# A change to a kernel

A Trainium2 kernel in raw Bass. Each change is traced through the code before it is run; then its result is given, and at the end why.

## The inputs

The reference program's inputs, by name, type and shape:

~~~text
x: float32 [2, 256, 512]
ctx_4096: float32 [2, 512, 512]
L0_attn_norm_w: float32 [512]
L0_attn_in_proj_w: float32 [18560, 512]
L0_attn_conv_w: float32 [10240, 4]
L0_attn_conv_b: float32 [10240]
L0_attn_dt_bias: float32 [128]
L0_attn_A_log: float32 [128]
L0_attn_Dp: float32 [128]
L0_attn_gnorm_w: float32 [8192]
L0_attn_out_proj_w: float32 [512, 8192]
L0_xattn_x1_scale: float32 [1]
L0_xattn_x1_zp: float32 [1]
L0_xattn_x2_scale: float32 [1]
L0_xattn_x2_zp: float32 [1]
L0_ffn_up: float32 [16, 32, 128]
L0_ffn_down: float32 [16, 128, 32]
L0_ffn_perm: int32 [512]
~~~

## The kernel

This version passes the check below. Parts that the changes do not touch are left out, as marked.

~~~python
from contextlib import ExitStack
import concourse.bass as bass
from concourse import mybir
F32 = mybir.dt.float32
F32R = mybir.dt.float32r
BF16 = mybir.dt.bfloat16
I32 = mybir.dt.int32
ALU = mybir.AluOpType
ACT = mybir.ActivationFunctionType
P = 128
BATCH, SEQ, D = 2, 256, 512
TOK = BATCH * SEQ
TT = TOK // P
DK = D // P
GROUPS, HEADS, HD = 8, 128, 64
# ... lines 16 to 18 left out
CT = GC // P
STEPS = GROUPS * CT
TAPS = 4
PAR = TAPS + 1
NIN = 2 + 2 * CT
# ... lines 24 to 28 left out
W_RING, RAW_RING = 6, 6
WO_RING, RAWO_RING = 4, 2
E_RING = 4
# ... lines 32 to 37 stand in the diff
    if isinstance(value, int) and value <= 0:
        return
    eng.wait_ge(sem, value)
def is_first(n):
    return isinstance(n, int) and n == 0
def is_last(n):
    return isinstance(n, int) and n == GROUPS - 1
# ... lines 45 to 83 left out
def lagged(n, t, lag):
    return (n, t - lag) if t >= lag else (n - 1, t - lag + CT)
def decoder_layer(nc, x, ctx_in, w_in, w_dt, w_out, conv_first, conv_par, norm_w, dt_bias, a_log, d_skip,
                  gnorm, quant, up, down, perm, perm_by_part, out):
    acs_dram = nc.dram_tensor("acs_rows", [HEADS, 3, BATCH, P], F32, kind="Internal").ap()
    with ExitStack() as ctx:
        def sb(name, shape, dt=F32):
            return ctx.enter_context(nc.sbuf_tensor(name, shape, dt))
        def psum(name, shape):
            return ctx.enter_context(nc.psum_tensor(name, shape, F32))
        def sem(name):
            return ctx.enter_context(nc.semaphore(name))
        res = sb("res", [P, TT, D])
        h_hi = sb("h_hi", [P, DK, TOK], F32R)
        h_lo = sb("h_lo", [P, DK, TOK], F32R)
        raw = sb("raw", [P, RAW_RING, DK * P])
        w_hi = sb("w_hi", [P, W_RING, DK * P], F32R)
        w_lo = sb("w_lo", [P, W_RING, DK * P], F32R)
        rawo = sb("rawo", [P, RAWO_RING, D])
        wo_hi = sb("wo_hi", [P, WO_RING, D], F32R)
        wo_lo = sb("wo_lo", [P, WO_RING, D], F32R)
        hid = sb("hid", [P, 4, TOK])
        gate = sb("gate", [P, 4, TOK])
        bc = sb("bc", [P, 2, TOK])
# ... lines 108 to 119 left out
        ones = sb("ones", [P, 1])
# ... lines 121 to 136 left out
        mv = sb("mv", [P, TT, 2])
        rstd = sb("rstd", [P, TT])
# ... lines 139 to 141 left out
        qs = sb("qs", [P, 4])
        qd = sb("qd", [P, 8])
        qa = sb("qa", [P, TT])
        qb = sb("qb", [P, TT])
        rowq = sb("rowq", [P, TT])
        ones_b = sb("ones_b", [P, P], BF16)
        perm_row = sb("perm_row", [P, D])
        iota_row = sb("iota_row", [P, D])
        perm_col_i = sb("perm_col_i", [P, DK], I32)
# ... lines 151 to 156 stand in the diff
        ps_y = psum("ps_y", [P, 512])
        ps_t = psum("ps_t", [P, 512])
        s_x = [sem(f"x_loaded{t}") for t in range(TT)]
# ... lines 160 to 164 left out
        s_ctx = [sem(f"context_loaded{i}") for i in range(2)]
        s_hi = sem("w_hi_done")
        s_lo = sem("w_lo_done")
        s_ohi = sem("wo_hi_done")
        s_olo = sem("wo_lo_done")
        s_in = sem("in_ready")
# ... lines 171 to 195 left out
        s_ou = sem("wo_used")
        s_oin = sem("out_half_ready")
        s_of = sem("out_added")
# ... lines 199 to 219 left out
        s_dtw = sem("dt_weights_split")
        s_perm = sem("perm_loaded")
        s_pk = sem("perm_kept")
# ... lines 223 to 236 stand in the diff
        s_x1 = sem("norm_scaled")
        s_q1 = sem("norm_quantised")
# ... lines 239 to 244 stand in the diff
        s_px = sem("row_terms_added")
        s_f = sem("features")
        s_ft = sem("features_turned")
        s_fhi = sem("features_hi")
        s_flo = sem("features_lo")
        s_p = sem("features_permuted")
        s_phi = sem("permuted_hi")
        s_plo = sem("permuted_lo")
        s_up = sem("up_ready")
        s_gl = sem("gelu_done")
# ... lines 255 to 257 left out
        s_store = sem("out_tile_ready")
        s_out = sem("out_stored")
        e_flat = e[:, :, :, :, :, :].rearrange("p s h k b i -> p (s h k b i)").rearrange("p (a n) -> p a n", n=TOK)
        v = gate
        u_in = e_flat[:, 0:TT, :]
        sp_e, sp_w, sp_v, sp_a = (gate[:, i, :] for i in range(4))
        sp_c, sp_l = e_flat[:, 4, :], e_flat[:, 5, :]
        dt_h, acs = z[:, 0, :], z[:, 1, :]
        one_row, sp_r, r1 = sq[:, :], sqsum[:, :], e_flat[:, 6, :]
        perm_row_i = perm_row[:, :].bitcast(I32)
        wdt_raw = rawo[:, 0, :]
# ... lines 269 to 290 stand in the diff
            if tile[0] == "B0":
                return 16
            return (NIN // RAW_RING * 16) * place(n, tile)[0] + 16 * (ring_index(n, tile) // RAW_RING + 1)
# ... lines 294 to 308 left out
        def _(sp):
            def load_in(n, tile):
                j = tile_index(n, tile)
                wait(sp, s_lo, j - RAW_RING + 1)
                sp.dma_start(raw[:, w_slot(n, tile), :], w_in[bass.ds(j, 1), :, :].rearrange("a p c -> (a p) c"))\
                  .then_inc(s_raw[w_slot(n, tile)], 16)
            for t in range(TT):
                sp.dma_start(res[:, t, :], x[t * P:(t + 1) * P, :]).then_inc(s_x[t], 16)
            sp.dma_start(wdt_raw, w_dt).then_inc(s_wdt, 16)
# ... lines 318 to 321 left out
            for dst, src in loads:
                sp.dma_start(dst, src).then_inc(s_par, 16)
            def load_out(m, q):
                wait(sp, s_olo, CT * m + q - RAWO_RING + 1)
                sp.dma_start(rawo[:, q % RAWO_RING, :], w_out[bass.ds(CT * m + q, 1), :, :]
                             .rearrange("a p c -> (a p) c")).then_inc(s_rawo[q % RAWO_RING], 16)
            def load_rows(m, q):
                u = CT * m + q
                wait(sp, s_y, u - E_RING + 1)
# ... lines 331 to 333 left out
            def load_context(c):
                wait(sp, s_q2, c - 1)
                sp.dma_start(craw[:, c % 2, :], ctx_in[c // DK, (c % DK) * P:(c % DK + 1) * P, :])\
                  .then_inc(s_ctx[c % 2], 16)
            def store_acs():
                sp.wait_ge(s_dtv, 3)
                for k in range(3):
                    sp.dma_start(acs_dram[:, k, :, :], acs.rearrange("p (b c i) -> p c b i", b=BATCH, c=2)
                                 [:, min(k, 1), :, :]).then_inc(s_acs, 16)
                sp.wait_ge(s_acs, 16 * 3)
                sp.wait_ge(s_res, TT)
            def step(n, t):
                if t + 1 < CT and not (is_first(n) and t < 3):
                    load_rows(n, t + 1)
                if t + 1 == CT and not is_last(n):
# ... lines 349 to 356 stand in the diff
                    load_out(0, 1)
                if is_first(n) and t == 2:
                    store_acs()
                    for q in range(E_RING):
                        load_rows(0, q)
# ... lines 362 to 367 stand in the diff
                step(0, t)
            with sp.Fori(1, GROUPS - 1) as n:
                for t in range(CT):
                    step(n, t)
            sp.dma_start(perm_row_i, perm.partition_broadcast(P)).then_inc(s_perm, 16)
            sp.dma_start(perm_col_i[:, :], perm_by_part).then_inc(s_perm, 16)
# ... lines 374 to 388 stand in the diff
            pool.wait_ge(s_pp, 3)
            pool.affine_select(out=ident[:, :], in_=ident[:, :], compare_op=ALU.not_equal, fill=1.0, base=0,
# ... lines 391 to 396 left out
            pool.iota(iota_row[:, :], [[1, D]], base=0, channel_multiplier=0,
                      allow_small_or_imprecise_dtypes=True).then_inc(s_iota, 1)
            pool.iota(dcol[:, :], [[P, DK]], base=0, channel_multiplier=1,
                      allow_small_or_imprecise_dtypes=True).then_inc(s_iota, 1)
# ... lines 401 to 403 left out
            pool.tensor_tensor(wo_lo[:, dt_slot, :], wdt_raw, wo_hi[:, dt_slot, :].bitcast(F32),
                               ALU.subtract).then_inc(s_dtw, 1)
            def split(j, slot):
                pool.wait_ge(s_hi, j + 1)
                wait(pool, s_in, j - W_RING + 1)
                pool.tensor_tensor(w_lo[:, slot, :], raw[:, slot, :], w_hi[:, slot, :].bitcast(F32),
                                   ALU.subtract).then_inc(s_lo, 1)
            def split_in(n, tile):
                split(tile_index(n, tile), w_slot(n, tile))
            def split_out(m, q):
                u = CT * m + q
                pool.wait_ge(s_ohi, u + 1)
                wait(pool, s_ou, u - WO_RING + 1)
                pool.tensor_tensor(wo_lo[:, q % WO_RING, :], rawo[:, q % RAWO_RING, :],
                                   wo_hi[:, q % WO_RING, :].bitcast(F32), ALU.subtract).then_inc(s_olo, 1)
# ... lines 419 to 445 left out
            def step(n, t):
                tiles = following(n, t)
                lead = is_first(n) and t < 4
# ... lines 449 to 489 left out
            last_m = GROUPS - 1
            decays_off(last_m, CT - 2)
            add_square(last_m, CT - 3)
            split_out(last_m, CT - 2)
# ... lines 494 to 509 stand in the diff
                act.wait_ge(s_raw[slot], loaded)
                wait(act, s_in, j - W_RING + 1)
                act.activation(w_hi[:, slot, :], raw[:, slot, :], ACT.Copy).then_inc(s_hi, 1)
            def cast_in(n, tile):
                cast(tile_index(n, tile), w_slot(n, tile), raw_count(n, tile))
            def cast_out(m, q):
                act.wait_ge(s_rawo[q % RAWO_RING], (CT // RAWO_RING * 16) * m + 16 * (q // RAWO_RING + 1))
                wait(act, s_ou, CT * m + q - WO_RING + 1)
                act.activation(wo_hi[:, q % WO_RING, :], rawo[:, q % RAWO_RING, :], ACT.Copy).then_inc(s_ohi, 1)
            def tap0(n, tile):
                act.wait_ge(s_in, tile_index(n, tile) + 1)
                if tile == ("h", 0):
                    act.wait_ge(s_curc, n + 1)
                if tile[0] == "h":
                    wait(act, s_z1, CT * n + tile[1] - 3)
                else:
                    act.wait_ge(s_sc, 2 * n + 2)
                at = param_slot(tile) * PAR
                act.activation(conv_dst(tile), in_bank(n, tile), ACT.Identity, scale=curc[:, at + 3:at + 4],
                               bias=curc[:, at + 4:at + 5]).then_inc(s_tap0, 1)
            def tanh_of(c, order, dst):
                act.wait_ge(s_taps, c + 1)
                wait(act, s_conv, c - 1)
                act.activation(th[:, order % 2, :], dst, ACT.Tanh, scale=0.5).then_inc(s_cth, 1)
            def conv_tanh(n, tile):
                tanh_of(conv_index(n, tile), conv_order(n, tile), conv_dst(tile))
            def tap0_first(tile):
                act.wait_ge(s_in, tile_index(0, tile) + 1)
                par, at = conv_par_of(tile)
                act.activation(conv_dst(tile), in_bank(0, tile), ACT.Identity, scale=par[:, at + 3:at + 4],
                               bias=par[:, at + 4:at + 5]).then_inc(s_tap0, 1)
            def gate_tanh(m, q):
                act.wait_ge(s_in, tile_index(m, ("g", q)) + 1)
                wait(act, s_gate, CT * m + q)
                act.activation(gth[:, :], in_bank(m, ("g", q)), ACT.Tanh, scale=0.5).then_inc(s_gth, 1)
            def exps(m, q):
                u = CT * m + q
                act.wait_ge(s_msk, u + 1)
                if q == 0:
                    act.wait_ge(s_curg, 2 * m + 2)
                for late in (0, 1):
                    for hh in range(2):
                        for b in range(BATCH):
                            h = 2 * q + hh
                            a = e[:, q % E_RING, hh, 2, b, :] if late else e[:, q % E_RING, hh, 0:2, b, :]
                            last = act.activation(a, a, ACT.Exp, bias=nag[:, 2 * b + late, h:h + 1])
                    last.then_inc(s_exp, 1)
            def z_high_and_square(m, q):
                u = CT * m + q
                act.wait_ge(s_z, u + 1)
                wait(act, s_ou, u - 3)
                act.activation(z_hi[:, q % 4, :], z[:, q % 2, :], ACT.Copy,
                               scale=curs[:, CT + q:CT + q + 1]).then_inc(s_zhi, 1)
                if q == 0:
                    wait(act, s_ss, m)
# ... lines 565 to 570 stand in the diff
            def dt_log():
                act.wait_ge(s_dtv, 2)
# ... lines 573 to 575 left out
                act.activation(sp_r, sp_l, ACT.Exp, scale=-1.0).then_inc(s_dta, 1)
            def step(n, t):
                tiles = following(n, t)
                extra, earlier = extra_of(n, t), extra_of(n, t - 1)
                lead = is_first(n) and t < 4
                if not (is_first(n) and t < 2):
                    gate_tanh(*lagged(n, t, 2))
                for tile in tiles:
                    cast_in(*tile)
                if earlier:
# ... lines 586 to 591 stand in the diff
                if not lead:
                    exps(*lagged(n, t, 1))
# ... lines 594 to 610 left out
            act.activation(wo_hi[:, dt_slot, :], wdt_raw, ACT.Copy).then_inc(s_pa, 1)
# ... lines 612 to 615 left out
            for k in range(DK):
                act.activation(h_hi[:, k, :], ps_o[:, k, :], ACT.Copy, scale=nw[:, k:k + 1]).then_inc(s_nhi, 1)
# ... lines 618 to 626 left out
                for t in range(CT):
                    step(n, t)
# ... lines 629 to 670 stand in the diff
            def step_of(ins):
                chain[0] += 1
                ins.then_inc(s_v, 1)
                dve.wait_ge(s_v, chain[0])
            dve.memset(ones[:, :], 1.0)
            dve.memset(ones_b[:, :], 1.0)
            dve.memset(one_row, 1.0)
            for t in range(TT):
                dve.wait_ge(s_x[t], 16)
                dve.bn_stats(stats[:, t, :], res[:, t, :]).then_inc(s_v, 1)
            for t in range(TT):
                dve.wait_ge(s_v, t + 1)
                dve.bn_aggr(mv[:, t, :], stats[:, t, :]).then_inc(s_v, 1)
            chain[0] = 2 * TT
            dve.wait_ge(s_v, 2 * TT)
            dve.tensor_scalar(rstds[:, 0, :], mv[:, :, 1], EPS, None, ALU.add).then_inc(s_var, 1)
# ... lines 687 to 690 left out
            for t in range(TT):
                dve.tensor_scalar(v[:, t, :], res[:, t, :], mv[:, t, 0:1], rstds[:, 1, t:t + 1],
                                  ALU.subtract, ALU.mult).then_inc(s_nt, 1)
            for t in range(TT):
                dve.tensor_scalar(u_in[:, t, :], res[:, t, :], mv[:, t, 0:1], rstds[:, 0, t:t + 1],
                                  ALU.subtract, ALU.mult).then_inc(s_u, 1)
            dve.wait_ge(s_par, 16 * 8)
            for k in range(DK):
                dve.wait_ge(s_nhi, k + 1)
                dve.scalar_tensor_tensor(h_lo[:, k, :], ps_o[:, k, :], nw[:, k:k + 1],
                                         h_hi[:, k, :].bitcast(F32), ALU.mult, ALU.subtract).then_inc(s_nlo, 1)
# ... lines 702 to 724 left out
            def dt_keep():
                dve.wait_ge(s_dtt, 1)
                dve.tensor_scalar(naT[:, :, :], ps_t[:, :].rearrange("p (c h) -> p c h", c=TT), -1.0, None,
                                  ALU.mult).then_inc(s_dtT, 1)
                dve.wait_ge(s_dtt, 2)
                dve.tensor_scalar(dtT[:, :, :], ps_y[:, :].rearrange("p (c h) -> p c h", c=TT), 0.5, None,
                                  ALU.mult).then_inc(s_dtT, 1)
# ... lines 732 to 736 left out
            def quant_params():
# ... lines 738 to 741 left out
                dve.tensor_copy(perm_col[:, :], perm_col_i[:, :]).then_inc(s_pk, 1)
                for k in range(2):
# ... lines 744 to 763 stand in the diff
                    dve.wait_ge(s_pk, 2)
                    dve.wait_ge(s_in, LEAD + NIN * GROUPS - 1)
                dve.tensor_scalar(take[:, k, :], perm_row[:, :], dcol[:, k:k + 1], None, ALU.is_equal)\
                   .then_inc(s_tp, 1)
                dve.tensor_scalar(put[:, k, :], iota_row[:, :], perm_col[:, k:k + 1], None, ALU.is_equal)\
                   .then_inc(s_tp, 1)
            def taps_of(c, dst, bank, par, at):
# ... lines 771 to 780 left out
            def silu_of(c, order, dst):
                dve.wait_ge(s_cth, c + 1)
                dve.scalar_tensor_tensor(dst, th[:, order % 2, :], 1.0, dst, ALU.add, ALU.mult).then_inc(s_conv, 1)
# ... lines 784 to 791 left out
            def turned(m, q):
                u = CT * m + q
                dve.wait_ge(s_t, u + 1)
                wait(dve, s_y, u - 1)
# ... lines 796 to 810 left out
            def decays_diagonal(m, q):
                u = CT * m + q
                dve.wait_ge(s_exp, 2 * u + 2)
                if q == 0:
                    dve.wait_ge(s_gm, 2 * m + 2)
                a = e[:, q % E_RING, :, 0::2, :, :].rearrange("p h k b i -> p h k (b i)")
                g = gm[:, 0::2, :, :].rearrange("p k b i -> p k (b i)").unsqueeze(1)\
                    .broadcast_to([P, 2, 2, BATCH * P])
                dve.tensor_tensor(a, a, g, ALU.mult).then_inc(s_ma, 1)
# ... lines 820 to 858 left out
            def step(n, t):
                extra, earlier = extra_of(n, t), extra_of(n, t - 1)
                lead = is_first(n) and t < 4
# ... lines 862 to 907 left out
                if not lead:
                    z_low(*lagged(n, t, 2))
                if t == 1 and not is_first(n) or t == 2 and is_first(n):
# ... lines 911 to 918 stand in the diff
            skip_params()
            for t in range(CT):
# ... lines 921 to 923 left out
                    step(n, t)
            quant_params()
# ... lines 926 to 940 stand in the diff
                for t in tiles:
                    dve.bn_aggr(mv[:, t, :], stats[:, t, :]).then_inc(s_v, 1)
                chain[0] += 2
                dve.wait_ge(s_v, chain[0])
                two = slice(tiles[0], tiles[0] + 2)
                dve.tensor_scalar(rstd[:, two], mv[:, two, 1], EPS, None, ALU.add).then_inc(s_ev, 1)
            def statistics(t):
                dve.bn_stats(stats[:, t, :], res[:, t, :]).then_inc(s_v, 1)
                chain[0] += 1
            def quant_scales(tiles):
                two = slice(tiles[0], tiles[0] + 2)
                step_of(dve.tensor_scalar(qa[:, two], rstd[:, two], qd[:, 0:1], None, ALU.mult))
                step_of(dve.tensor_tensor(qb[:, two], mv[:, two, 0], qa[:, two], ALU.mult))
# ... lines 954 to 962 stand in the diff
                for t in pair:
                    add_output(t)
                dve.wait_ge(s_of, TT * last_m + pair[1] + 1)
                for t in pair:
                    statistics(t)
                if 2 in pair:
                    dve.wait_ge(s_ep, 1)
                    quant_scales((0, 1))
                variance(pair)
            round_norm(0)
            round_norm(1)
            dve.wait_ge(s_ep, 2)
# ... lines 975 to 1013 stand in the diff
                src = feature_bank(k)
                step_of(dve.tensor_copy(f_hi[:, k, :], src))
# ... lines 1016 to 1022 stand in the diff
                (lh, ll), (rh, rl) = lhs, rhs
                pe.matmul(dst, lh, rh, start=first, stop=False)
                pe.matmul(dst, lh, rl, start=False, stop=False)
                return pe.matmul(dst, ll, rh, start=False, stop=last)
# ... lines 1027 to 1041 left out
            pe.matmul(ps_t[:, 0:GROUPS * CT], sel[:, :], d2[:, :], start=True, stop=True).then_inc(s_skip, 1)
            def project_tile(j, slot, bank):
                pe.wait_ge(s_lo, j + 1)
# ... lines 1045 to 1048 left out
                last.then_inc(s_in, 1)
# ... lines 1050 to 1065 left out
            def project(n, tile):
                bank_taken_from(n, tile)
                project_tile(tile_index(n, tile), w_slot(n, tile), in_bank(n, tile))
# ... lines 1069 to 1086 left out
            def scores(n):
# ... lines 1088 to 1092 left out
                for b in range(BATCH):
                    at = b * SEQ
# ... lines 1095 to 1098 left out
                for b in range(BATCH):
                    at = b * SEQ + P
# ... lines 1101 to 1103 left out
            def outputs(m, q):
                u = CT * m + q
                pe.wait_ge(s_tf, u + 1)
                pe.wait_ge(s_ma, u + 1)
                pe.wait_ge(s_mb, u + 1)
                wait(pe, s_z1, u)
                if q == 0:
                    pe.wait_ge(s_gm, 2 * m + 2)
                for b in range(BATCH):
                    at = b * SEQ
                    for half_seq in range(2):
                        for hh in range(2):
                            rows_ = slice(HD * hh, HD * (hh + 1))
                            w = hdt[:, q % 2, 2 * b + half_seq, HD * hh:HD * (hh + 1)]
                            if half_seq == 0:
                                last = pe.matmul(ps_y[rows_, at:at + SEQ], w, e[:, q % E_RING, hh, 0:2, b, :],
                                                 start=True, stop=False, skip_group_check=True)
                            else:
                                last = pe.matmul(ps_y[rows_, at + P:at + SEQ], w, e[:, q % E_RING, hh, 2, b, :],
                                                 start=False, stop=True, skip_group_check=True)
                last.then_inc(s_y, 1)
# ... lines 1125 to 1131 left out
            def last_token_sums():
                pe.wait_ge(s_tf, STEPS)
                pe.wait_ge(s_sqs, (CT - 1) * GROUPS - 1)
                pe.wait_ge(s_sq, STEPS)
                for t in range(TT):
                    for part in (sqsum, sq):
                        last = pe.matmul(ps_t[:, t:t + 1], part[:, t * P:(t + 1) * P], ones[:, :],
                                         start=(part is sqsum), stop=(part is sq))
                last.then_inc(s_ss, 1)
            def out_tile(m, q):
                u = CT * m + q
                pe.wait_ge(s_zlo, u + 1)
                pe.wait_ge(s_olo, u + 1)
                if is_first(m) and q == 0:
                    pe.wait_ge(s_taps, conv_index(0, ("h", 2)) + 1)
                    pe.wait_ge(s_gate, 1)
                for t in range(TT):
                    cols = slice(t * P, (t + 1) * P)
                    if q == 0:
                        wait(pe, s_of, TT * m - TT + t + 1)
                    last = split3(out_bank(t), (z_hi[:, q % 4, cols], z_lo[:, q % 4, cols]),
                                  (wo_hi[:, q % WO_RING, :], wo_lo[:, q % WO_RING, :]), q == 0, q == CT - 1)
                    if is_last(m) and q == CT - 1 and t == 1:
                        last.then_inc(s_oin, 1)
                last.then_inc(s_ou, 1)
            def step(n, t):
                tiles = step_tiles(n, t)
                lead = is_first(n) and t < 4
# ... lines 1160 to 1162 left out
                if is_first(n) and t == 3:
                    turn(0, 0)
                    turn(0, 1)
                    outputs(0, 0)
                if not lead:
                    turn(*lagged(n, t, 1))
# ... lines 1169 to 1181 stand in the diff
                    turn(0, 2)
                    outputs(0, 1)
                    out_tile(0, 0)
            project_tile(0, 0, ps_in[:, 0, :])
# ... lines 1186 to 1190 left out
            for t in range(CT):
                step(GROUPS - 1, t)
            last_m = GROUPS - 1
# ... lines 1194 to 1283 stand in the diff
_INS = ["x", "ctx", "w_in", "w_dt", "w_out", "conv_first", "conv_par", "norm_w", "dt_bias", "a_log", "d_skip",
        "gnorm", "quant", "up", "down", "perm", "perm_by_part"]
def lay_out(np, i):
    w = np.asarray(i["L0_attn_in_proj_w"])
    bcn = GROUPS * P
    def tiles(rows):
        r = rows.reshape(-1, P, DK, P)
# ... lines 1291 to 1313 left out
    return {
        "x": np.asarray(i["x"]).reshape(TOK, D),
        "ctx": np.asarray(i["ctx_4096"]),
        "w_in": w_in, "w_dt": w_dt, "w_out": w_out, "conv_first": conv_first, "conv_par": conv_par,
        "norm_w": np.asarray(i["L0_attn_norm_w"]).reshape(DK, P).T,
        "dt_bias": np.asarray(i["L0_attn_dt_bias"]).reshape(HEADS, 1),
        "a_log": np.asarray(i["L0_attn_A_log"]).reshape(HEADS, 1),
# ... lines 1321 to 1328 stand in the diff
def kernel(**inputs):
    import numpy as np
# ... lines 1331 to 1333 left out
    laid = lay_out(np, inputs)
# ... lines 1335 to 1343 left out
~~~

## The check

Each version is built for the chip and then run in the instruction-level simulator with its race detector on. The run must end, and the outputs must be finite and agree with the reference within bounds. A version can fail by a data race, a semaphore race, a deadlock, NaN or inf, wrong values, a read of memory that it has not written, or a refusal by the build. The simulator fills memory that was never written with NaN and refuses most reads of bytes that still belong to an earlier tile.

## Change 1, to the kernel above

~~~diff
--- before.py
+++ after.py
@@ -32,6 +32,7 @@
 MASKED = -1e30
 CTX = 512
 FH, FD, FM = 16, 32, 128
+WARM_A, WARM_B = 18, 20
 MAGIC = 1.5 * 2.0 ** 23
 B_STEP, C_STEP = 4, 6
 def wait(eng, sem, value):
@@ -151,6 +152,8 @@
         perm_col = sb("perm_col", [P, DK])
         dcol = sb("dcol", [P, DK])
         craw = sb("craw", [P, 2, D])
+        offset = sb("offset", [P, 1])
+        negrow = sb("negrow", [1, P])
         q2 = sb("q2", [P, BATCH * DK, D], BF16)
         ps_in = psum("ps_in", [P, 2, 512])
         ps_o = psum("ps_o", [P, TT, 512])
@@ -223,14 +226,14 @@
         s_iota = sem("numbers_ready")
         s_qd = sem("quant_params")
         s_cs = sem("context_scaled")
-        s_cc = sem("context_clipped")
+        s_cc = sem("context_rounded")
         s_q2 = sem("context_quantised")
         s_ffw = sem("ffn_loaded")
         s_tp = sem("take_put_ready")
-        s_upz = sem("up_zeroed")
         s_uph = sem("up_hi_done")
         s_upl = sem("up_lo_done")
         s_cq = sem("q2_sums_ready")
+        s_cr = sem("q2_sums_kept")
         s_ev = sem("variance_ready")
         s_ep = sem("rstd_ready")
         s_aff = sem("quant_scales")
@@ -239,6 +242,7 @@
         s_q1t = sem("q1_turned")
         s_q1a = sem("q1T_kept_scalar")
         s_q1v = sem("q1T_kept_vector")
+        s_late = sem("residual_finished")
         s_rs = sem("q1_sums_ready")
         s_rq = sem("row_terms_ready")
         s_pr = sem("product_ready")
@@ -269,22 +273,24 @@
         dt_slot = WO_RING - 1
         e1 = e_flat[:, 0:TT, :]
         q1 = e_flat[:, 4:6, :].rearrange("p a n -> p (a n)").bitcast(BF16).rearrange("p (t d) -> p t d", t=TT)
-        q1T = e_flat[:, 6:8, :].rearrange("p a n -> p (a n)").bitcast(BF16).rearrange("p (k n) -> p k n", k=DK)
+        q1T = e_flat[:, 6:8, :].rearrange("p a n -> p (a n)").bitcast(BF16)\
+            .rearrange("p (b k n) -> p b k n", b=BATCH, k=DK)
         take = w_hi[:, 0:DK, :]
         put = w_lo[:, 0:DK, :]
-        up_raw = rawo[:, 0, :].rearrange("p (a m) -> p a m", a=DK)
-        up_hi, up_lo = (a[:, :, :].rearrange("p k (j m) -> p k j m", j=4) for a in (wo_hi, wo_lo))
-        down_sb = rawo[:, 1, :].rearrange("p (h d) -> p h d", h=FH)
+        up_raw = raw[:, 0, :].rearrange("p (k m) -> p k m", k=DK)
+        down_sb = raw[:, 1, :].rearrange("p (h d) -> p h d", h=FH)
+        up_hi, up_lo = (w[:, DK, :].rearrange("p (k m) -> p k m", k=DK) for w in (w_hi, w_lo))
+        colrow = craw[0:1, :, :]
         f_hi, f_lo = h_hi, h_lo
         p_hi, p_lo = z_hi, z_lo
-        gel = [gate[:, i, :] for i in range(4)] + [hid[:, i, :] for i in range(4)] + \
-            [e_flat[:, i, :] for i in range(4, 10)] + [bc[:, i, :] for i in range(2)]
+        gel = [gate[:, i:i + 2, :] for i in (0, 2)] + [hid[:, i:i + 2, :] for i in (0, 2)] + \
+            [e_flat[:, i:i + 2, :] for i in (4, 6, 8)] + [bc[:, :, :]]
         def out_bank(t):
             return ps_o[:, t, :]
         def feature_bank(k):
             return (ps_in[:, 0, :], ps_in[:, 1, :], ps_y[:, :], ps_t[:, :])[k]
-        def wide_bank(i):
-            return ps_o[:, i % 4, :]
+        def up_banks(i):
+            return ps_o[:, 2 * (i % 2):2 * (i % 2) + 2, :]
         def w_slot(n, tile):
             return ring_index(n, tile) % W_RING
         def raw_count(n, tile):
@@ -349,8 +355,6 @@
                     load_rows(n + 1, 0)
                 for tile in after_following(n, t):
                     load_in(*tile)
-                if is_last(n):
-                    load_context(t)
                 if is_first(n) and t == 1:
                     sp.wait_ge(s_dtw, 1)
                     load_out(0, 0)
@@ -362,6 +366,8 @@
                 if is_first(n) and t < 3:
                     return
                 load_out(*lagged(n, t, 1))
+                if is_last(n):
+                    load_context(t)
             for tile in step_tiles(0, 0) + step_tiles(0, 1):
                 load_in(*tile)
             for t in range(CT):
@@ -374,15 +380,16 @@
             for t in range(CT):
                 step(GROUPS - 1, t)
             load_out(GROUPS - 1, CT - 1)
-            sp.wait_ge(s_olo, STEPS)
-            sp.dma_start(up_raw, up).then_inc(s_ffw, 16)
-            sp.dma_start(down_sb, down).then_inc(s_ffw, 16)
+            sp.wait_ge(s_lo, NIN * GROUPS)
+            sp.dma_start(raw[:, 0, :], up).then_inc(s_ffw, 16)
+            sp.dma_start(raw[:, 1, :], down).then_inc(s_ffw, 16)
             for t in range(TT):
                 sp.wait_ge(s_store, t + 1)
                 sp.dma_start(out[t * P:(t + 1) * P, :], res[:, t, :]).then_inc(s_out, 16)
             sp.wait_ge(s_out, 16 * TT)
         @block.gpsimd
         def _(pool):
+            pool.memset(offset[:, :], -(MAGIC + 128.0))
             pool.memset(half[:, :, :], -0.5).then_inc(s_pp, 1)
             pool.memset(ident[:, :], 0.0).then_inc(s_pp, 1)
             pool.memset(sel[:, :], 1.0).then_inc(s_pp, 1)
@@ -494,16 +501,12 @@
             decays_off(last_m, CT - 1)
             split_out(last_m, CT - 1)
             add_square(last_m, CT - 2)
+            pool.wait_ge(s_uph, 1)
+            pool.tensor_tensor(up_lo, up_raw, up_hi.bitcast(F32), ALU.subtract).then_inc(s_upl, 1)
             group_rms(last_m)
             for k, tiles in enumerate((slice(0, 2), slice(2, 4), slice(0, 2), slice(2, 4))):
                 pool.wait_ge(s_ev, k + 1)
                 pool.tensor_tensor(rstd[:, tiles], rstd[:, tiles], half[:, 0, tiles], ALU.pow).then_inc(s_ep, 1)
-            pool.wait_ge(s_ep, 4)
-            for j in range(4):
-                r = slice(FD * j, FD * (j + 1))
-                pool.wait_ge(s_uph, j + 1)
-                pool.tensor_tensor(up_lo[r, :, j, :], up_raw[r, :, :], up_hi[r, :, j, :].bitcast(F32),
-                                   ALU.subtract).then_inc(s_upl, 1)
         @block.scalar
         def _(act):
             def cast(j, slot, loaded):
@@ -565,6 +568,14 @@
                 else:
                     wait(act, s_sqs, (CT - 1) * m + q - 1)
                 act.activation(sqsum[:, :] if q == 0 else sq[:, :], z[:, q % 2, :], ACT.Square).then_inc(s_sq, 1)
+            def context_scale(c):
+                act.wait_ge(s_ctx[c % 2], 16 * (c // 2 + 1))
+                act.wait_ge(s_qd, 1)
+                act.activation(craw[:, c % 2, :], craw[:, c % 2, :], ACT.Relu, scale=qd[:, 1:2], bias=qs[:, 3:4])\
+                   .then_inc(s_cs, 1)
+            def context_keep(c):
+                act.wait_ge(s_cc, c + 1)
+                act.activation(q2[:, c, :], craw[:, c % 2, :], ACT.Identity, bias=offset[:, :]).then_inc(s_q2, 1)
             def dt_exp():
                 act.wait_ge(s_dtv, 1)
                 act.activation(sp_e, sp_a, ACT.Exp, scale=-1.0).then_inc(s_dta, 1)
@@ -586,6 +597,10 @@
                     conv_tanh(n, earlier)
                 if not lead:
                     cast_out(*lagged(n, t, 2))
+                if is_last(n) and t >= 2:
+                    context_keep(t - 2)
+                if is_last(n) and t >= 1:
+                    context_scale(t - 1)
                 tap0(n, ("h", t))
                 if is_first(n) and t == 3:
                     exps(0, 1)
@@ -629,42 +644,46 @@
             for t in range(CT):
                 step(GROUPS - 1, t)
             last_m = GROUPS - 1
+            exps(last_m, CT - 1)
             gate_tanh(last_m, CT - 2)
-            exps(last_m, CT - 1)
+            context_scale(CT - 1)
+            context_keep(CT - 2)
             cast_out(last_m, CT - 2)
             z_high_and_square(last_m, CT - 2)
             cast_out(last_m, CT - 1)
+            context_keep(CT - 1)
             gate_tanh(last_m, CT - 1)
+            act.wait_ge(s_ffw, 32)
+            act.wait_ge(s_in, NIN * GROUPS)
+            act.activation(up_hi, up_raw, ACT.Copy).then_inc(s_uph, 1)
             z_high_and_square(last_m, CT - 1)
             act.preload_act_table(ACT.Gelu)
-            for t in range(TT):
+            def norm_scale(t):
                 act.wait_ge(s_aff, t // 2 + 1)
-                act.activation(e1[:, t, :], res[:, t, :], ACT.Identity, scale=qa[:, t:t + 1],
+                act.activation(e1[:, t, :], res[:, t, :], ACT.Relu, scale=qa[:, t:t + 1],
                                bias=qb[:, t:t + 1]).then_inc(s_x1, 1)
+            act.wait_ge(s_cq, 1)
+            act.activation(colrow, ps_in[0:1, :, :], ACT.Copy).then_inc(s_cr, 1)
+            for t in range(TT):
+                norm_scale(t)
             act.wait_ge(s_q1t, 1)
-            act.activation(q1T[:, 0:2, :].rearrange("p a n -> p (a n)"), ps_y[:, :].bitcast(BF16), ACT.Copy)\
+            act.activation(q1T[:, 0, :, :], ps_y[:, :].bitcast(BF16).rearrange("p (k n) -> p k n", k=DK), ACT.Copy)\
                .then_inc(s_q1a, 1)
-            act.wait_ge(s_rq, 1)
-            for t in range(TT):
-                act.activation(res[:, t, :], res[:, t, :], ACT.Identity, bias=rowq[:, t:t + 1]).then_inc(s_px, 1)
-            act.wait_ge(s_ffw, 32)
-            act.wait_ge(s_ou, STEPS)
-            for w in (wo_hi, wo_lo):
-                act.activation(w[:, :, :].rearrange("p a n -> p (a n)"), ones[:, :].broadcast_to([P, WO_RING * D]),
-                               ACT.Copy, scale=0.0).then_inc(s_upz, 1)
-            act.wait_ge(s_upz, 2)
-            for j in range(4):
-                r = slice(FD * j, FD * (j + 1))
-                act.activation(up_hi[r, :, j, :], up_raw[r, :, :], ACT.Copy).then_inc(s_uph, 1)
+            act.wait_ge(s_q1t, 2)
+            act.activation(q1T[:, 1, 0:2, :], ps_t[:, :].bitcast(BF16).rearrange("p (k n) -> p k n", k=DK)[:, 0:2, :],
+                           ACT.Copy).then_inc(s_q1a, 1)
             act.wait_ge(s_ft, 1)
             for k in range(DK):
                 act.activation(f_hi[:, k, :], feature_bank(k), ACT.Copy).then_inc(s_fhi, 1)
+            act.wait_ge(s_rq, 1)
+            for t in range(TT):
+                act.activation(res[:, t, :], res[:, t, :], ACT.Identity, bias=rowq[:, t:t + 1]).then_inc(s_late, 1)
             for k in range(DK):
                 act.wait_ge(s_p, k + 1)
-                act.activation(p_hi[:, k, :], wide_bank(k), ACT.Copy).then_inc(s_phi, 1)
-            for h in range(FH):
-                act.wait_ge(s_up, h + 1)
-                act.activation(gel[h], wide_bank(h), ACT.Gelu).then_inc(s_gl, 1)
+                act.activation(p_hi[:, k, :], feature_bank(k), ACT.Copy).then_inc(s_phi, 1)
+            for i in range(FH // 2):
+                act.wait_ge(s_up, i + 1)
+                act.activation(gel[i], up_banks(i), ACT.Gelu).then_inc(s_gl, 1)
         @block.vector
         def _(dve):
             chain = [0]
@@ -744,20 +763,16 @@
                     dve.reciprocal(qd[:, k:k + 1], qs[:, 2 * k:2 * k + 1])
                     dve.tensor_scalar(qd[:, 2 + k:3 + k], qs[:, 2 * k + 1:2 * k + 2], -128.0, None, ALU.add)
                 step_of(dve.tensor_tensor(qd[:, 4:5], qs[:, 0:1], qs[:, 2:3], ALU.mult))
-                dve.scalar_tensor_tensor(qd[:, 5:6], qd[:, 2:3], -1.0, qd[:, 4:5], ALU.mult, ALU.mult)
+                step_of(dve.tensor_scalar(qd[:, 5:6], qd[:, 2:3], -1.0, None, ALU.mult))
+                dve.wait_ge(s_iota, 1)
+                dve.tensor_scalar(negrow[:, :], iota_row[0:1, 0:P], 0.0, qd[0:1, 5:6], ALU.mult, ALU.add)
                 dve.tensor_scalar(qd[:, 6:7], qd[:, 2:3], float(D), None, ALU.mult)
                 dve.scalar_tensor_tensor(qd[:, 7:8], qd[:, 3:4], -1.0, qd[:, 4:5], ALU.mult, ALU.mult)\
                    .then_inc(s_qd, 1)
-            def context(c):
-                dve.wait_ge(s_ctx[c % 2], 16 * (c // 2 + 1))
-                if c == 0:
-                    dve.wait_ge(s_qd, 1)
-                a = craw[:, c % 2, :]
-                dve.tensor_scalar(a, a, qd[:, 1:2], qs[:, 3:4], ALU.mult, ALU.add).then_inc(s_cs, 1)
+            def context_round(c):
                 dve.wait_ge(s_cs, c + 1)
-                dve.tensor_scalar(a, a, 0.0, 255.0, ALU.max, ALU.min).then_inc(s_cc, 1)
-                dve.wait_ge(s_cc, c + 1)
-                dve.tensor_scalar(q2[:, c, :], a, MAGIC, -(MAGIC + 128.0), ALU.add, ALU.add).then_inc(s_q2, 1)
+                dve.tensor_scalar(craw[:, c % 2, :], craw[:, c % 2, :], 255.0, MAGIC, ALU.min, ALU.add)\
+                   .then_inc(s_cc, 1)
             def one_hot(k):
                 if k == 0:
                     dve.wait_ge(s_iota, 2)
@@ -911,8 +926,8 @@
                     masked_scores(n)
                 if t == 2 and not is_first(n):
                     mean_square(n - 1)
-                if is_last(n):
-                    context(t)
+                if is_last(n) and t >= 1:
+                    context_round(t - 1)
             dt_abs()
             taps(0, ("B0", 0))
             dt_w()
@@ -926,15 +941,19 @@
             for t in range(CT):
                 step(GROUPS - 1, t)
             last_m = GROUPS - 1
+            decays_diagonal(last_m, CT - 2)
             gated(last_m, CT - 2)
-            decays_diagonal(last_m, CT - 2)
             turned(last_m, CT - 1)
             skip_and_gate(last_m, CT - 2)
             decays_diagonal(last_m, CT - 1)
             z_low(last_m, CT - 2)
+            context_round(CT - 1)
             gated(last_m, CT - 1)
+            one_hot(0)
             skip_and_gate(last_m, CT - 1)
             z_low(last_m, CT - 1)
+            for k in range(1, DK):
+                one_hot(k)
             mean_square(last_m)
             def variance(tiles):
                 dve.wait_ge(s_v, chain[0])
@@ -954,9 +973,12 @@
                 dve.tensor_scalar(qb[:, two], qb[:, two], -1.0, qs[:, 1:2], ALU.mult, ALU.add).then_inc(s_aff, 1)
             def round_norm(t):
                 dve.wait_ge(s_x1, t + 1)
-                step_of(dve.tensor_scalar(e1[:, t, :], e1[:, t, :], 0.0, 255.0, ALU.max, ALU.min))
-                dve.tensor_scalar(q1[:, t, :], e1[:, t, :], MAGIC, -(MAGIC + 128.0), ALU.add, ALU.add)\
-                   .then_inc(s_q1, 1)
+                step_of(dve.tensor_scalar(e1[:, t, :], e1[:, t, :], 255.0, MAGIC, ALU.min, ALU.add))
+                dve.tensor_scalar(q1[:, t, :], e1[:, t, :], -(MAGIC + 128.0), None, ALU.add).then_inc(s_q1, 1)
+            def normalise(t):
+                dve.wait_ge(s_ep, 3 + t // 2)
+                dve.tensor_scalar(e1[:, t, :], res[:, t, :], mv[:, t, 0:1], rstd[:, t:t + 1],
+                                  ALU.subtract, ALU.mult).then_inc(s_f, 1)
             dve.wait_ge(s_r, GROUPS)
             for pair, ready in (((0, 1), (s_oin, 1)), ((2, 3), (s_ou, STEPS))):
                 dve.wait_ge(*ready)
@@ -975,39 +997,34 @@
             quant_scales((2, 3))
             round_norm(2)
             round_norm(3)
-            for k in range(DK):
-                one_hot(k)
-            dve.wait_ge(s_cq, 1)
-            for t in range(2):
-                step_of(dve.scalar_tensor_tensor(res[:, t, :], ps_in[:, t // 2, :], qd[:, 5:6], res[:, t, :],
-                                                 ALU.mult, ALU.add))
-            dve.wait_ge(s_q1t, 1)
-            dve.tensor_copy(q1T[:, 2:4, :].rearrange("p a n -> p (a n)"), ps_t[:, :].bitcast(BF16)).then_inc(s_q1v, 1)
-            for t in range(2, TT):
-                step_of(dve.scalar_tensor_tensor(res[:, t, :], ps_in[:, t // 2, :], qd[:, 5:6], res[:, t, :],
-                                                 ALU.mult, ALU.add))
-            dve.wait_ge(s_rs, 1)
-            dve.tensor_scalar(rowq[:, :], ps_y[:, 0:TT], qd[:, 6:7], qd[:, 7:8], ALU.subtract, ALU.mult)\
-               .then_inc(s_rq, 1)
-            for t in range(TT):
-                dve.wait_ge(s_px, t + 1)
+            dve.wait_ge(s_q1t, 2)
+            dve.tensor_copy(q1T[:, 1, 2:4, :], ps_in[:, 1, :].bitcast(BF16).rearrange("p (k n) -> p k n", k=DK)[:, 2:4, :])\
+               .then_inc(s_q1v, 1)
+            def add_product(t):
                 dve.wait_ge(s_pr, t + 1)
                 step_of(dve.scalar_tensor_tensor(res[:, t, :], out_bank(t), qd[:, 4:5], res[:, t, :],
                                                  ALU.mult, ALU.add))
                 statistics(t)
-                if t % 2:
-                    variance((t - 1, t))
-            for t in range(TT):
-                dve.wait_ge(s_ep, 3 + t // 2)
-                dve.tensor_scalar(e1[:, t, :], res[:, t, :], mv[:, t, 0:1], rstd[:, t:t + 1],
-                                  ALU.subtract, ALU.mult).then_inc(s_f, 1)
+            add_product(0)
+            add_product(1)
+            variance((0, 1))
+            add_product(2)
+            normalise(0)
+            normalise(1)
+            add_product(3)
+            variance((2, 3))
+            dve.wait_ge(s_rs, 1)
+            dve.tensor_scalar(rowq[:, :], ps_y[:, 0:TT], qd[:, 6:7], qd[:, 7:8], ALU.subtract, ALU.mult)\
+               .then_inc(s_rq, 1)
+            normalise(2)
+            normalise(3)
             for k in range(DK):
                 dve.wait_ge(s_fhi, k + 1)
                 dve.tensor_tensor(f_lo[:, k, :], feature_bank(k), f_hi[:, k, :].bitcast(F32), ALU.subtract)\
                    .then_inc(s_flo, 1)
             for k in range(DK):
                 dve.wait_ge(s_phi, k + 1)
-                dve.tensor_tensor(p_lo[:, k, :], wide_bank(k), p_hi[:, k, :].bitcast(F32), ALU.subtract)\
+                dve.tensor_tensor(p_lo[:, k, :], feature_bank(k), p_hi[:, k, :].bitcast(F32), ALU.subtract)\
                    .then_inc(s_plo, 1)
             for k in range(DK):
                 dve.wait_ge(s_dn, k + 1)
@@ -1016,7 +1033,8 @@
                 dve.tensor_tensor(f_lo[:, k, :], src, f_hi[:, k, :].bitcast(F32), ALU.subtract).then_inc(s_dlo, 1)
             for t in range(TT):
                 dve.wait_ge(s_fin, t + 1)
-                dve.tensor_tensor(res[:, t, :], res[:, t, :], wide_bank(t), ALU.add).then_inc(s_store, 1)
+                dve.wait_ge(s_late, t + 1)
+                dve.tensor_tensor(res[:, t, :], res[:, t, :], out_bank(t), ALU.add).then_inc(s_store, 1)
         @block.tensor
         def _(pe):
             def split3(dst, lhs, rhs, first, last):
@@ -1169,13 +1187,13 @@
                     outputs(*lagged(n, t, 2))
                 for tile in tiles[1:-1]:
                     project(*tile)
-                if not lead:
-                    out_tile(*lagged(n, t, 3))
+                project(*tiles[-1])
                 if t == 1 and not is_first(n):
                     scores(n)
                 if t == 2 and not is_first(n):
                     token_sums(n - 1)
-                project(*tiles[-1])
+                if not lead:
+                    out_tile(*lagged(n, t, 3))
                 if is_first(n) and t == 2:
                     scores(0)
                 if is_first(n) and t == 3:
@@ -1194,90 +1212,102 @@
             turn(last_m, CT - 1)
             outputs(last_m, CT - 2)
             project(last_m, ("g", CT - 1))
+            outputs(last_m, CT - 1)
             out_tile(last_m, CT - 3)
-            outputs(last_m, CT - 1)
             out_tile(last_m, CT - 2)
+            last_token_sums()
+            out_tile(last_m, CT - 1)
+            def keep_busy(bank, count):
+                for _ in range(count):
+                    pe.matmul(bank, ones_b[:, :], q2[:, 0, :], start=True, stop=True, skip_group_check=True)
             pe.wait_ge(s_q2, BATCH * DK)
             pe.wait_ge(s_taps, LEAD_CONV + NCONV * GROUPS - 2)
             pe.wait_ge(s_gate, STEPS)
             for b in range(BATCH):
                 for k in range(DK):
-                    last = pe.matmul(ps_in[:, b, :], ones_b[:, :], q2[:, b * DK + k, :],
+                    last = pe.matmul(ps_in[0:1, b, :], ones_b[:, 0:1], q2[:, b * DK + k, :],
                                      start=(k == 0), stop=(k == DK - 1))
             last.then_inc(s_cq, 1)
-            last_token_sums()
-            out_tile(last_m, CT - 1)
             pe.wait_ge(s_z1, STEPS)
+            keep_busy(ps_y[:, :], WARM_A)
+            pe.wait_ge(s_cr, 1)
+            pe.wait_ge(s_of, TT * GROUPS)
+            for t in range(TT):
+                pe.matmul(out_bank(t), negrow[:, :], colrow[:, t // 2, :], start=True, stop=False,
+                          skip_group_check=True)
             pe.wait_ge(s_ms, GROUPS)
             for t in range(TT):
                 pe.wait_ge(s_q1, t + 1)
                 for k in range(DK):
-                    bank = (ps_t if k >= 2 else ps_y)[:, :].bitcast(BF16)
-                    at = (k % 2) * TOK + t * P
+                    bank = (ps_y[:, :] if t < 2 else ps_t[:, :] if k < 2 else ps_in[:, 1, :]).bitcast(BF16)
+                    at = k * 2 * P + (t % 2) * P
                     last = pe.transpose(bank[:, at:at + P], q1[:, t, k * P:(k + 1) * P], ident_b[:, :])
-            last.then_inc(s_q1t, 1)
-            def product(t, ks):
-                for k in ks:
-                    last = pe.matmul(out_bank(t), q1T[:, k, t * P:(t + 1) * P], q2[:, (t // 2) * DK + k, :],
-                                     start=(k == 0), stop=(k == DK - 1), skip_group_check=True)
-                return last
-            pe.wait_ge(s_q1a, 1)
-            pe.wait_ge(s_of, TT * GROUPS)
-            for t in range(TT):
-                product(t, (0, 1))
-            pe.wait_ge(s_q1v, 1)
-            for t in range(TT):
+                if t % 2:
+                    last.then_inc(s_q1t, 1)
+            for t in range(TT):
+                pe.wait_ge(s_q1a, t // 2 + 1)
+                if t // 2:
+                    pe.wait_ge(s_q1v, 1)
                 for k in range(DK):
-                    last = pe.matmul(ps_y[:, t:t + 1], q1T[:, k, t * P:(t + 1) * P], ones_b[:, 0:1],
-                                     start=(k == 0), stop=(k == DK - 1))
+                    last = pe.matmul(out_bank(t), q1T[:, t // 2, k, (t % 2) * P:(t % 2 + 1) * P],
+                                     q2[:, (t // 2) * DK + k, :], start=False, stop=(k == DK - 1),
+                                     skip_group_check=True)
+                last.then_inc(s_pr, 1)
+            for t in range(TT):
+                for k in range(DK):
+                    last = pe.matmul(ps_y[:, t:t + 1], q1T[:, t // 2, k, (t % 2) * P:(t % 2 + 1) * P],
+                                     ones_b[:, 0:1], start=(k == 0), stop=(k == DK - 1))
             last.then_inc(s_rs, 1)
-            for t in range(TT):
-                product(t, (2, 3)).then_inc(s_pr, 1)
+            keep_busy(ps_in[:, 0, :], WARM_B)
             for t in range(TT):
                 pe.wait_ge(s_f, t + 1)
+                if t == 0:
+                    pe.wait_ge(s_rq, 1)
                 for k in range(DK):
                     last = pe.transpose(feature_bank(k)[:, t * P:(t + 1) * P], e1[:, t, k * P:(k + 1) * P],
                                         ident[:, :])
             last.then_inc(s_ft, 1)
             pe.wait_ge(s_tp, 2 * DK)
-            for d in range(DK):
-                pe.wait_ge(s_flo, d + 1)
-                for k in range(DK):
+            for k in range(DK):
+                for d in range(DK):
+                    pe.wait_ge(s_flo, max(k, d) + 1)
                     for part in (f_hi, f_lo):
-                        last = pe.matmul(wide_bank(k), take[:, d, k * P:(k + 1) * P], part[:, d, :],
+                        last = pe.matmul(feature_bank(k), take[:, d, k * P:(k + 1) * P], part[:, d, :],
                                          start=(d == 0 and part is f_hi), stop=(d == DK - 1 and part is f_lo),
                                          skip_group_check=True)
-                    if d == DK - 1:
-                        last.then_inc(s_p, 1)
-            def up_product(h):
-                if h < 4:
-                    pe.wait_ge(s_plo, h + 1)
-                else:
-                    pe.wait_ge(s_gl, h - 3)
-                if h >= 4 and h % 4 == 0:
-                    pe.wait_ge(s_plo, h // 4 + 1)
-                k, j = h // 4, h % 4
-                split3(wide_bank(h), (up_hi[:, k, j, :], up_lo[:, k, j, :]), (p_hi[:, k, :], p_lo[:, k, :]),
-                       True, True).then_inc(s_up, 1)
+                last.then_inc(s_p, 1)
+            def up_pair(i):
+                k, heads = i // 2, (2 * (i % 2), 2 * (i % 2) + 1)
+                pe.wait_ge(s_plo, k + 1)
+                wait(pe, s_gl, i - 1)
+                for w, p in ((up_hi, p_hi), (up_hi, p_lo), (up_lo, p_hi)):
+                    for j in heads:
+                        r = slice(FD * j, FD * (j + 1))
+                        last = pe.matmul(ps_o[:, j, :], w[r, k, :], p[r, k, :], start=(w is up_hi and p is p_hi),
+                                         stop=(w is up_lo), skip_group_check=True)
+                last.then_inc(s_up, 1)
             def down_product(k):
-                pe.wait_ge(s_gl, 4 * k + 4)
+                pe.wait_ge(s_gl, 2 * k + 2)
                 for h in range(4 * k, 4 * k + 4):
                     last = pe.matmul(feature_bank(k)[FD * (h % 4):FD * (h % 4) + FD, :], down_sb[:, h, :],
-                                     gel[h], start=True, stop=True, skip_group_check=True)
+                                     gel[h // 2][:, h % 2, :], start=True, stop=True, skip_group_check=True)
                 last.then_inc(s_dn, 1)
             def put_back(k, t):
                 pe.wait_ge(s_dlo, k + 1)
                 for part in (f_hi, f_lo):
-                    last = pe.matmul(wide_bank(t), part[:, k, t * P:(t + 1) * P], put[:, k, :],
+                    last = pe.matmul(out_bank(t), part[:, k, t * P:(t + 1) * P], put[:, k, :],
                                      start=(k == 0 and part is f_hi), stop=(k == DK - 1 and part is f_lo),
                                      skip_group_check=True)
                 if k == DK - 1:
                     last.then_inc(s_fin, 1)
-            pe.wait_ge(s_upl, 4)
-            for h in range(FH):
-                up_product(h)
-            for k in range(DK):
-                down_product(k)
+            pe.wait_ge(s_upl, 1)
+            up_pair(0)
+            up_pair(1)
+            for k in range(1, DK):
+                up_pair(2 * k)
+                up_pair(2 * k + 1)
+                down_product(k - 1)
+            down_product(DK - 1)
             for k in range(DK):
                 for t in range(TT):
                     put_back(k, t)
@@ -1321,8 +1351,8 @@
         "d_skip": np.asarray(i["L0_attn_Dp"]).reshape(GROUPS * CT, 2).T,
         "gnorm": np.asarray(i["L0_attn_gnorm_w"]).reshape(GROUPS * CT, P).T,
         "quant": quant,
-        "up": np.asarray(i["L0_ffn_up"]).reshape(DK, P, FM).transpose(1, 0, 2),
-        "down": np.asarray(i["L0_ffn_down"]).transpose(1, 0, 2),
+        "up": np.asarray(i["L0_ffn_up"]).reshape(DK, P, FM).transpose(1, 0, 2).reshape(P, DK * FM),
+        "down": np.asarray(i["L0_ffn_down"]).transpose(1, 0, 2).reshape(P, FH * FD),
         "perm": np.asarray(i["L0_ffn_perm"]),
         "perm_by_part": np.asarray(i["L0_ffn_perm"]).reshape(DK, P).T,
     }
~~~

### Trace

1. Hunks in order. Constants WARM_A and WARM_B; new SBUF `offset` [P,1] and `negrow` [1,P]. Semaphores: `s_upz` goes, `s_cr` and `s_late` come. `q1T` is relaid as (b k n); `up_raw`/`down_sb` move to raw slots 0 and 1; `up_hi`/`up_lo` to slot 4 of w_hi/w_lo; `colrow` is craw row 0; `gel` becomes 8 pairs. SP moves `load_context(t)` after `load_out` and the FFN load behind s_lo. Pool adds an offset memset and one up split. ACT takes context scale/keep, q1T parts and a late res bias. DVE takes rounding, negrow, earlier one-hots and reordered products. PE reorders `out_tile`/`project`, and gets negrow matmuls, new transpose banks, permute into feature banks, `up_pair` and interleaved down. The host reshapes up and down.

2. Sizes. HEADS/GROUPS*HD is 16*64 = 1024 columns, so CT = 8, STEPS = 64, NIN = 18, NIN*GROUPS = 144. There are BATCH*DK = 8 contexts, one per step of the last group. SBUF growth is under 1 KiB; the total cannot be formed.

3. Can the context pipeline deadlock? At last-group step t: SP `load_context(t)` waits s_q2 >= t-1, i.e. keep(t-2), which ACT runs in step t. keep(t-2) waits s_cc t-1, from `context_round(t-2)` at the end of DVE step t-1, which waits scale(t-2) in ACT step t-1, which waits the load of SP step t-2. t=2: keep(0), round(0) in step 1, scale(0) in ACT step 1, load(0) in SP step 0. SP is held until the middle of ACT step t. Up to there ACT uses `cast_in` of `following` tiles, loaded earlier through `after_following`, and `cast_out` lag 2, loaded in SP step t-1. No cycle. Tail: scale(7) needs load(7), which needs keep(5) in ACT step 7; round(7) on DVE precedes gated(7), and keep(7) on ACT precedes gate_tanh(7), so these close.

4. Context buffers and values. scale(t-1) and keep(t-2) touch opposite craw slots. Relu(scale*x+bias), min 255, add MAGIC, then ACT Identity with `offset` = -(MAGIC+128): exact in fp32, and -128..127 fits BF16. Who orders `offset`? Its memset leads the Pool queue; DVE waits s_iota 1 before s_qd, and `context_scale` waits s_qd. The Trainium skill's PSUM page calls the ScalarE/VectorE/GpSimdE queues strict FIFO, while the GPSIMD page warns about Pool cores between instructions; each Q7 core serves its own partitions in order, and instruction completion needs all cores, so the first memset is done when the iota completes.

5. negrow. `step_of` waits for qd[:,5:6] before it is read as a pointer scalar; iota_row is awaited by s_iota 1. negrow is -qd2. PE reads it after s_cr, behind s_cq, s_q2, s_qd, and s_qd increments after negrow on DVE. `chain` grows by one together with s_v; quant_params sits outside the Fori.

6. PE step reorder. `project(*tiles[-1])` now precedes scores, token sums and `out_tile`. Could its bank need something behind them? Banks are freed by taps or gated. masked_scores and mean_square come after z_low at the end of the DVE step. add_output needs s_r, hence mean_square of step 2, so it cannot precede gated of step 2; `out_tile(n-1,7)` is issued in PE step 2. z_low needs z_high, whose wait s_ou u-3 with u lag 2 is met by older out tiles. The bank_taken_from lines are left out; the printed ones show no cycle.

7. PE tail. outputs(7) before out_tile(5): s_ma 64 needs exps(7) and diagonal(7); s_z1 63 needs skip_and_gate(6). s_ou is 61 after step 7; z_high(6) wants 59, cast_out(7) wants 60, split_out(7) wants 60. DVE reaches diagonal(7) after skip_and_gate(6). exps(7) ahead of gate_tanh(6) needs only masks made in step 7, since no tail prints them. last_token_sums needs s_sq 64 from z_high(7); that needs ACT's s_ffw 32 and s_in 144, both satisfied because project g7 and every split precede. Pool runs add_square(6) before waiting s_uph, so ACT's s_sqs 55 is met.

8. Is 144 the final s_in and s_lo? `one_hot` already waits LEAD+143. Eight groups of 18 make 144, consistent with LEAD = 1; a LEAD of 1 or more leaves 144 reachable. take/put use slots 0..3 and up slot 4, all after s_in. raw slots are overwritten after s_lo 144, and ACT's read precedes each s_lo.

9. PSUM. Context sums write ps_in row 0; ACT copies both banks, then s_cr. keep_busy in ps_y follows s_z1 64. negrow products start ps_o after s_of 32 and mark all 512 columns of 128 partitions; the q1T matmuls with start=False add. Transposes: t<2 to ps_y at k*256+(t%2)*128, ending at 1023; t>=2 to ps_t for k 0,1 (0..511) and ps_in[1] for k 2,3 (512..1023). ACT and DVE read exactly those slices. ps_t is free by s_ms, ps_in[1] by s_cr. Row sums overwrite ps_y only after s_q1a 2. Feature transposes wait s_rq, and s_q1v is already met, so every bank is free.

10. Algebra and the late bias. add_product gives qd4*(sum q1q2 - qd2*sum q2). rowq is constant along a row, so the normalisation is unchanged without it. Does ACT's in-place res write race with normalise? It comes after s_ft, behind s_f 4. The final DVE add waits s_late t+1. normalise(0) waits s_ep 3; variance((2,3)) touches other columns. rowq waits s_rs, issued by PE with no dependence on s_f, so no cycle.

11. Permute. Writing feature_bank(0) at k=0,d=0 waits s_flo 1, so both readers have left; by k=1 s_flo is 4. p_hi/p_lo read the same banks, and down_product(k-1) follows the s_plo k+1 wait.

12. up_pair. Operands start at partitions 0, 32, 64, 96, K = 32; the Trainium skill's TensorE page permits these. Different row tiles of one tiling mode must not write one bank and quadrant unordered: within `up_pair` head j always writes bank j, so they do not. Pair i holds heads 2i, 2i+1, as `gel[h // 2][:, h % 2, :]` reads. The products are hi*hi, hi*lo, lo*hi, with start on the first. down_sb is covered through s_ffw 32, s_uph, s_upl. put_back follows s_gl 8.

13. Weighing: no certain fault is found. The riskiest new accesses are the ps_in[1] transposes, closed by `pe.wait_ge(s_cr, 1)`, and ACT's late res write, closed by `act.wait_ge(s_ft, 1)`. Unseen DVE/Pool step lines leave some deadlock risk. A pass is forecast.

Verdict before the run: it passes the check (chance of passing: 80 in 100).

### Result

The version passed the check. It also gave the right result on a Trainium2 chip.

## Why change 1 passed

A near version failed with a data race:

~~~text
PsumBankConflict: PSUM bank conflict (core 0): Activation READ(ps_t) and the earlier DVE READ(ps_t) both use PSUM bank 7, partitions 0-31, and nothing orders them: the earlier instruction is DVE instruction #885 and engine Activation is only synchronized with DVE instructions through #884.
Prior Instruction I-3337 : DVE TensorCopy wait:S[q1_turned]>=2 out=[dt.bfloat16@e_set+7680:[[12288, 128], [1, 512]]] in=[dt.bfloat16@ps_t_set+512:[[1024, 128], [1, 512]]]  update:S[q1T_kept_vector]++1
[cut]
~~~

From that version to this one:

~~~diff
--- before.py
+++ after.py
@@ -999,5 +999,5 @@
             round_norm(3)
             dve.wait_ge(s_q1t, 2)
-            dve.tensor_copy(q1T[:, 1, 2:4, :], ps_t[:, :].bitcast(BF16).rearrange("p (k n) -> p k n", k=DK)[:, 2:4, :])\
+            dve.tensor_copy(q1T[:, 1, 2:4, :], ps_in[:, 1, :].bitcast(BF16).rearrange("p (k n) -> p k n", k=DK)[:, 2:4, :])\
                .then_inc(s_q1v, 1)
             def add_product(t):
@@ -1240,5 +1240,5 @@
                 pe.wait_ge(s_q1, t + 1)
                 for k in range(DK):
-                    bank = (ps_y, ps_t)[t // 2][:, :].bitcast(BF16)
+                    bank = (ps_y[:, :] if t < 2 else ps_t[:, :] if k < 2 else ps_in[:, 1, :]).bitcast(BF16)
                     at = k * 2 * P + (t % 2) * P
                     last = pe.transpose(bank[:, at:at + P], q1[:, t, k * P:(k + 1) * P], ident_b[:, :])
~~~

The weakest place is the second pair of q1 transposes. ACT waits `act.wait_ge(s_q1t, 2)` and reads `ps_t` for k 0 and 1. DVE waits `dve.wait_ge(s_q1t, 2)` and copies k 2 and 3. One increment releases both engines, and no printed wait orders the two copies against each other.

They are kept apart by bank. PE uses `(ps_y[:, :] if t < 2 else ps_t[:, :] if k < 2 else ps_in[:, 1, :])`, and DVE reads `ps_in[:, 1, :]`. That bank is free: PE has passed `pe.wait_ge(s_cr, 1)`, which follows ACT's `colrow` copy.

In the near version both halves lay in `ps_t`. The message names the DVE TensorCopy I-3337, reading from element 512 of `ps_t_set`, and an Activation READ of `ps_t`, both in bank 7. The Activation is likely the `q1T[:, 1, 0:2, :]` copy. The columns were disjoint, which does not help.

The rule comes from the message and from the Trainium skill's PSUM page: two engines may not use one bank and 32-partition quadrant at once, reads against reads included. The kernel before the change gave ACT `ps_y` and DVE `ps_t`, so its pair had separate banks. The near version on a chip: not run.

The trace in hindsight. Step 9 decided it: it placed k 0 and 1 in `ps_t` and k 2 and 3 in `ps_in[1]`, with "ACT and DVE read exactly those slices". It closed who writes the banks and when they are free, but never asked whether the two engines' reads may share a bank, which is what the near version broke. Step 6 rested on left-out bank and residual lines, step 7 on unprinted mask lines, and step 8 on an unprinted LEAD. The pass settles the deadlock doubt of step 13 for this build.

To carry over. When a change splits the evacuation of PSUM between ScalarE and VectorE behind one semaphore value, check that the two reads use different banks or quadrants, or are ordered; disjoint columns of one bank are not enough.
